# A change to a kernel

A Trainium2 kernel in raw Bass. Each change is traced through the code before it is run; then its result is given, and at the end why.

## The inputs

From the reference program:

~~~python
kernel_name = 'mk_hybrid_d1_jaxref_r8_6e7c26'
~~~

The reference program's inputs, by name, type and shape:

~~~text
L0_attn_a_x: float32 [32, 256, 128]
L0_attn_a_Wq: float32 [128, 128]
L0_attn_a_bq: float32 [128]
L0_attn_a_Wk: float32 [128, 128]
L0_attn_a_bk: float32 [128]
L0_attn_a_Wv: float32 [128, 128]
L0_attn_a_bv: float32 [128]
L0_attn_a_Wo: float32 [128, 128]
L0_attn_a_bo: float32 [128]
L0_attn_b_w_q: float32 [128, 128]
L0_attn_b_s_q: float32 []
L0_attn_b_b_q: float32 [128]
L0_attn_b_w_k: float32 [128, 128]
L0_attn_b_s_k: float32 []
L0_attn_b_b_k: float32 [128]
L0_attn_b_w_v: float32 [128, 128]
L0_attn_b_s_v: float32 []
L0_attn_b_b_v: float32 [128]
L0_attn_b_w_o: float32 [128, 128]
L0_attn_b_s_o: float32 []
L0_attn_b_b_o: float32 [128]
L0_ffn_W: float32 [128, 128]
L0_ffn_b: float32 [128]
L0_ffn_lora_down: float32 [4, 100]
L0_ffn_lora_up: float32 [50, 4]
L0_ffn_down_aux: float32 [100, 128]
L0_ffn_up_aux: float32 [128, 50]
~~~

## The kernel

This version passes the check below.

~~~python
import concourse.bass as bass
from concourse import mybir
from contextlib import ExitStack
TURNS, HALF = 64, 32
T, C, H, D = 256, 128, 16, 8
TT = T // 128
TERMS = [(0, 0), (0, 1), (0, 2), (1, 0), (1, 1), (2, 0)]
TERM_RUNS = [(0, 3), (1, 2), (2, 1)]
KMAX = 72
KALL = 74
SLOTS = H // 2
LN_EPS = 1e-5
FIRST, LAST = -5, TURNS + 3
UNROLL = 4
SEGMENTS = [(FIRST, 12, False), (7, 20, True), (27, 12, False), (39, 20, True), (59, 9, False)]
assert SEGMENTS[-1][0] + SEGMENTS[-1][1] - 1 == LAST
ST_BANK = [0, 1, 2] * 5 + [1]
ST_BEFORE = [max(j for j in range(-H, h) if ST_BANK[j % H] == ST_BANK[h]) for h in range(H)]
class Step:
    def __init__(self, c, i=None):
        self.c, self.i = c, i
    def has(self, off):
        return 0 <= self.c + off < TURNS
    def second(self, off):
        return self.c + off >= HALF
    def ring(self, off, size):
        return (self.c + off) % size
    def lin(self, per, off, extra=0):
        base = per * (self.c + off) + extra
        return base if self.i is None else self.i * (UNROLL * per) + base
def reach(eng, sem, n, per, off, extra=0):
    if per * (n.c + off) + extra > 0:
        eng.wait_ge(sem, n.lin(per, off, extra))
def reach_all(eng, n, *targets):
    values = [(sem, n.lin(per, off, extra)) for sem, per, off, extra in targets if per * (n.c + off) + extra > 0]
    if n.i is not None:
        values = [(sem, eng.to_reg(value)) for sem, value in values]
    for sem, value in values:
        eng.wait_ge(sem, value)
def steps(eng, body):
    for first, count, looped in SEGMENTS:
        if looped:
            with eng.Fori(0, count // UNROLL) as i:
                for u in range(UNROLL):
                    body(Step(first + u, i))
        else:
            for c in range(first, first + count):
                body(Step(c))
PACKS = {
    "pack_first": [("ident", 128, 128), ("wqT0", 128, 128), ("wkT0", 128, 128), ("cols0", 128, 3), ("cols1", 128, 3),
                   ("lo_downT", 100, 4), ("aux_down", 100, 128), ("lo_upT", 4, 50), ("aux_upT", 50, 128),
                   ("wfT", 128, 128)],
    "pack_second": [("cos_t", 128, 512), ("sin_t", 128, 512), ("wqT1", 128, 128), ("wkT1", 128, 128)]
                   + [(f"{w}{a}{r}", 128, 128) for a in range(2)
                      for w, r in (("wvT", ""), ("woT", ""), ("woP", 0), ("woP", 1))],
    "pack_rows": [("bo0", 128, 128), ("bo1", 128, 128), ("bf", 128, 128), ("scal", 128, 4)],
}
def build(nc, io, out):
    F32, BF16 = mybir.dt.float32, mybir.dt.bfloat16
    ALU, ACT, AX = mybir.AluOpType, mybir.ActivationFunctionType, mybir.AxisListType.X
    ctx = ExitStack()
    with ctx:
        def sb(name, shape, dt=F32):
            return ctx.enter_context(nc.sbuf_tensor(name, shape, dt))
        def sem(name):
            return ctx.enter_context(nc.semaphore(name))
        mid = nc.dram_tensor("mid", [HALF, T, C], F32, kind="Internal").ap()
        parts_dram = nc.dram_tensor("parts_dram", [2, 3, 2, 128, T], BF16, kind="Internal").ap()
        rsum_dram = nc.dram_tensor("rsum_dram", [128, 32], F32, kind="Internal").ap()
        packed = {}
        for name, fields in PACKS.items():
            tile = sb(name, [128, sum(width for _, _, width in fields)])
            at = 0
            for field, rows, width in fields:
                packed[field] = tile[0:rows, at:at + width]
                at += width
            packed[name] = tile[:, :]
        ident, wfT = packed["ident"], packed["wfT"]
        cos_t, sin_t = (packed[f].rearrange("p (w t) -> p w t", w=2) for f in ("cos_t", "sin_t"))
        wqT, wkT, wvT, woT, cols, bo_rows = ([packed[f"{f}{a}"] for a in range(2)]
                                             for f in ("wqT", "wkT", "wvT", "woT", "cols", "bo"))
        woP = [[packed[f"woP{a}{r}"] for r in range(2)] for a in range(2)]
        bf_rows, scal = packed["bf"], packed["scal"]
        lo_downT, aux_down, lo_upT, aux_upT = (packed[f] for f in ("lo_downT", "aux_down", "lo_upT", "aux_upT"))
        bv_rep = sb("bv_rep", [128, 2, 128])
        lo1 = sb("lo1", [4, 128])
        lo2 = sb("lo2", [50, 128])
        half_neg = sb("half_neg", [128, TT])
        xa = sb("xa", [128, 2, 2, TT, C])
        xr = sb("xr", [128, 2, 2, TT, C])
        x2 = sb("x2", [128, 2, 2, TT, C])
        xn = sb("xn", [128, TT, C])
        xnT = sb("xnT", [128, 4, T])
        qk_raw = sb("qk_raw", [128, 2, T])
        qk_swap = sb("qk_swap", [128, 2, T])
        qk_cos = sb("qk_cos", [128, 2, T])
        qk = sb("qk", [128, 2, 2, T])
        rest = sb("rest", [128, 2, T])
        part = sb("part", [128, 3, 2, T], BF16)
        qs = sb("qs", [KALL + 22, 4, H, T], BF16)
        ks = sb("ks", [KALL + 22, 4, H, T], BF16)
        mx = sb("mx", [128, 2, TT, H])
        mrow = sb("mrow", [H, 2, 2, T], BF16)
        vpad = sb("vpad", [128, 2, TT, 2, 8, 32])
        pt = sb("pt", [128, 4, 4, TT, T])
        o_sb = sb("o_sb", [128, 2, 2, T])
        rs = sb("rs", [128, 32])
        rinv = sb("rinv", [128, 32])
        rb = sb("rb", [128, 2, T])
        ctxn = sb("ctxn", [128, 2, T])
        xb = sb("xb", [128, TT, C])
        x1 = sb("x1", [128, TT, C])
        x1b = sb("x1b", [128, TT, C])
        x1n = sb("x1n", [128, TT, C])
        x1nT = sb("x1nT", [128, T])
        st1 = sb("st1", [128, TT, 6])
        mv1 = sb("mv1", [128, TT, 2])
        ve1 = sb("ve1", [128, TT])
        rstd1 = sb("rstd1", [128, TT])
        st2 = sb("st2", [128, TT, 6])
        mv2 = sb("mv2", [128, TT, 2])
        ve2 = sb("ve2", [128, TT])
        rstd2 = sb("rstd2", [128, TT])
        ps_st = ctx.enter_context(nc.psum_tensor("ps_st", [128, 3, TT, T], F32))
        ps_mx = ctx.enter_context(nc.psum_tensor("ps_mx", [128, 2, TT, T], F32))
        ps_pv = ctx.enter_context(nc.psum_tensor("ps_pv", [128, 2, T], F32))
        ps_small = ctx.enter_context(nc.psum_tensor("ps_small", [128, 2, 512], F32))
        consts_in, fill_in = sem("consts_in"), sem("fill_in")
        setup_pe, setup_dve, setup_pool = sem("setup_pe"), sem("setup_dve"), sem("setup_pool")
        xa_in = sem("xa_in")
        xr_in = sem("xr_in")
        x2_out = sem("x2_out")
        parts_out = sem("parts_out")
        stacks_in = sem("stacks_in")
        mrows_in = sem("mrows_in")
        rsum_in = sem("rsum_in")
        rinv_out = sem("rinv_out")
        rb_in = sem("rb_in")
        aggr1, aggr2 = sem("aggr1"), sem("aggr2")
        stats1, ve1_ok, rstd1_ok, xn_ok = sem("stats1"), sem("ve1_ok"), sem("rstd1_ok"), sem("xn_ok")
        xnT_ps, xnT_ok = sem("xnT_ps"), sem("xnT_ok")
        qk_ps, qk_ok, rope_a, rope_ok = sem("qk_ps"), sem("qk_ok"), sem("rope_a"), sem("rope_ok")
        part1_ok, part2_ok, rest_ok, parts_ok = sem("part1_ok"), sem("part2_ok"), sem("rest_ok"), sem("parts_ok")
        v_ps, v_ok = sem("v_ps"), sem("v_ok")
        mx_ps = sem("mx_ps")
        mx_ok = sem("mx_ok")
        mrow_ps, mrow1_ok, mrow2_ok = sem("mrow_ps"), sem("mrow1_ok"), sem("mrow2_ok")
        st_ps = sem("st_ps")
        exp_ok = sem("exp_ok")
        pv_ps = sem("pv_ps")
        o_ok, rinv_ok, norm_ok = sem("o_ok"), sem("rinv_ok"), sem("norm_ok")
        y_ps, xb_ok, x1_ok, x1b_ok = sem("y_ps"), sem("xb_ok"), sem("x1_ok"), sem("x1b_ok")
        stats2, ve2_ok, rstd2_ok, x1n_ok = sem("stats2"), sem("ve2_ok"), sem("rstd2_ok"), sem("x1n_ok")
        x1nT_ps, x1nT_ok = sem("x1nT_ps"), sem("x1nT_ok")
        z_ps, x2_ok = sem("z_ps"), sem("x2_ok")
        SMALL = {"xnT": (4, xnT_ok), "mrow": (1, mrow2_ok), "qk": (4, qk_ok), "x1nT": (-3, x1nT_ok),
                 "y": (-2, x1_ok), "v": (1, v_ok), "z": (-3, x2_ok)}
        ORDER = list(SMALL)
        def small(n, name, later=0):
            return ps_small[:, (n.c - later + ORDER.index(name)) % 2]
        def small_bank_free(eng, n, name):
            for at in range(ORDER.index(name) - 2, -3 * len(ORDER), -2):
                off, reader = SMALL[ORDER[at % len(ORDER)]]
                off += at // len(ORDER)
                if n.has(off):
                    return reach(eng, reader, n, 1, off + 1)
        block = ctx.enter_context(nc.Block())
        N_CONST = 16 * len(PACKS)
        N_FIXED = 10
        def pair_of(tensor, n, off):
            view = tensor.rearrange("(g two) (i p) c -> p g two i c", two=2, p=128)
            base = (n.c + off) // 2 % (HALF // 2)
            if n.i is None:
                return view[:, base]
            return view[:, bass.ds(n.i * (UNROLL // 2) + base, 1)].rearrange("p g two i c -> p (g two) i c")
        @block.sync
        def _(sp):
            sp.dma_start(xa[:, 0], pair_of(io["x"], Step(FIRST), -FIRST)).then_inc(xa_in, 16)
            sp.dma_start(packed["pack_first"], io["pack_first"]).then_inc(consts_in, 16)
            sp.dma_start(packed["pack_rows"], io["pack_rows"].partition_broadcast(128)).then_inc(consts_in, 16)
            rows = KALL - 48
            for stack, value in ((qs, 0), (ks, 1)):
                sp.dma_start(stack[48:KALL], io["fill"][value].partition_broadcast(rows)
                             .unsqueeze(1).broadcast_to((rows, 4, H * T))).then_inc(fill_in, 16)
            sp.dma_start(packed["pack_second"], io["pack_second"]).then_inc(consts_in, 16)
            def load_x(n, off, to, done):
                sp.dma_start(to[:, (n.c + off) // 2 % 2], pair_of(mid if n.second(off) else io["x"], n, off)
                             ).then_inc(done, 16)
            def step(n):
                load_xa, load_xr = n.c % 2 and n.has(5) and n.c > FIRST, n.c % 2 and n.has(-1)
                store = n.c % 2 and n.has(-4)
                waits = []
                if n.has(1):
                    waits += [(mrows_in, 32, 1, 0), (mrow1_ok, 1, 2, 0), (mrow2_ok, 1, 2, 0)]
                if load_xa:
                    waits += [(xa_in, 8, 5, 0), (xn_ok, 1, 3, 0)]
                    if n.second(5):
                        waits += [(x2_out, 8, 7 - HALF, 0)]
                if load_xr:
                    waits += [(xr_in, 8, -1, 0), (xb_ok, 1, -3, 0)]
                reach_all(sp, n, *waits)
                if n.has(1):
                    for i in range(2):
                        sp.dma_start(qs[KMAX + i:KMAX + i + 1, n.ring(1, 4)], mrow[:, n.ring(1, 2), i]
                                     ).then_inc(mrows_in, 16)
                if load_xa:
                    load_x(n, 5, xa, xa_in)
                if load_xr:
                    load_x(n, -1, xr, xr_in)
                waits = []
                if n.has(-1):
                    waits += [(rsum_in, 32, -1, 0), (o_ok, 1, 0, 0), (rinv_ok, 1, -1, 0)]
                if store:
                    waits += [(x2_out, 8, -5, 0), (x2_ok, 1, -3, 0)]
                reach_all(sp, n, *waits)
                if n.has(-1):
                    for i in range(2):
                        sp.dma_start(rs[64 * i:64 * i + 64, :], o_sb[16 + i:128:32, n.ring(-1, 2)]
                                     ).then_inc(rsum_in, 16)
                if store:
                    sp.dma_start(pair_of(out if n.second(-4) else mid, n, -5), x2[:, (n.c - 5) // 2 % 2]
                                 ).then_inc(x2_out, 16)
                if n.has(3):
                    reach_all(sp, n, (parts_ok, 1, 4, 0), (stacks_in, 96, 3, 0))
                    sp.dma_start(parts_dram[n.ring(3, 2)].rearrange("s w p t -> p (s w) t"),
                                 part[:, :, :, :].rearrange("p s w t -> p (s w) t")).then_inc(parts_out, 16)
                    reach_all(sp, n,
                              (parts_out, 16, 4, 0),
                              (st_ps, 16, 0, 0))
                    src = parts_dram[n.ring(3, 2)].rearrange("s w (d h) t -> s w d (h t)", d=D)
                    row = 0
                    for a, many in TERM_RUNS:
                        q_src = src[a:a + 1, 0].broadcast_to((many, D, H * T))
                        sp.dma_start(qs[row:row + many * D, n.ring(3, 4)], q_src).then_inc(stacks_in, 16)
                        sp.dma_start(ks[row:row + many * D, n.ring(3, 4)], src[0:many, 1]).then_inc(stacks_in, 16)
                        row += many * D
                if n.has(-1):
                    reach_all(sp, n, (rinv_ok, 1, 0, 0), (rb_in, 32, -1, 0))
                    sp.dma_start(rsum_dram, rinv[:, :]).then_inc(rinv_out, 16)
                    reach_all(sp, n, (rinv_out, 16, 0, 0), (norm_ok, 1, -1, 0))
                    back = rsum_dram.rearrange("(i j c) n -> i j (c n)", i=2, j=4)
                    for i in range(2):
                        sp.dma_start(rb[i:128:2], back[i].unsqueeze(1).broadcast_to((4, 16, 512))
                                     ).then_inc(rb_in, 16)
            steps(sp, step)
            sp.wait_ge(x2_out, 8 * TURNS)
        @block.gpsimd
        def _(pool):
            fixed = [(half_neg[:, :], -0.5), (vpad[:, :, :, :, :, :], 0.0)]
            fixed += [(vpad[:, ring, s, i, :, 16 + i:32:2], 1.0)
                      for i in range(2) for ring in range(2) for s in range(TT)]
            assert len(fixed) == N_FIXED
            for done, (place, value) in enumerate(fixed):
                nc.gpsimd.memset(place, value).then_inc(setup_pool, 1)
                pool.wait_ge(setup_pool, done + 1)
            pool.wait_ge(setup_dve, 5)
            def step(n):
                if n.has(-3):
                    reach(pool, ve2_ok, n, 1, -2)
                    nc.gpsimd.tensor_tensor(rstd2[:, :], ve2[:, :], half_neg[:, :], ALU.pow).then_inc(rstd2_ok, 1)
                if n.has(3):
                    now = qk[:, n.ring(3, 2)]
                    reach(pool, part1_ok, n, 1, 4)
                    nc.gpsimd.tensor_tensor(part[:, 1], now, part[:, 0], ALU.subtract)
                    nc.gpsimd.tensor_tensor(rest[:, :, :], now, part[:, 0], ALU.subtract).then_inc(rest_ok, 1)
                    reach(pool, rest_ok, n, 1, 4)
                    nc.gpsimd.tensor_tensor(part[:, 2], rest[:, :, :], part[:, 1], ALU.subtract).then_inc(parts_ok, 1)
                if n.has(-2):
                    reach(pool, rb_in, n, 32, -1)
                    reach(pool, y_ps, n, 1, -2)
                    nc.gpsimd.tensor_tensor(ctxn[:, :, :], o_sb[:, n.ring(-2, 2)], rb[:, :, :], ALU.mult
                                            ).then_inc(norm_ok, 1)
                    if n.c % 2 == 0:
                        reach(pool, xr_in, n, 8, 0)
                    reach(pool, x1_ok, n, 1, -2)
                    bias = bo_rows[int(n.second(-2))].unsqueeze(1).broadcast_to((128, TT, C))
                    nc.gpsimd.tensor_tensor(xb[:, :, :], xr[:, (n.c - 2) // 2 % 2, n.c % 2], bias, ALU.add
                                            ).then_inc(xb_ok, 1)
                if n.has(-3):
                    reach(pool, x2_ok, n, 1, -3)
                    nc.gpsimd.tensor_tensor(x1b[:, :, :], x1[:, :, :],
                                            bf_rows.unsqueeze(1).broadcast_to((128, TT, C)), ALU.add
                                            ).then_inc(x1b_ok, 1)
                if n.has(5):
                    reach(pool, ve1_ok, n, 1, 6)
                    nc.gpsimd.tensor_tensor(rstd1[:, :], ve1[:, :], half_neg[:, :], ALU.pow).then_inc(rstd1_ok, 1)
                if n.has(4) and not n.second(4):
                    reach(pool, qk_ok, n, 1, 5)
                    nc.gpsimd.tensor_tensor(qk_cos[:, :, :], qk_raw[:, :, :], cos_t, ALU.mult)
                    nc.gpsimd.tensor_tensor(qk_swap[:, :, :], qk_swap[:, :, :], sin_t, ALU.mult).then_inc(rope_a, 1)
                    reach(pool, rope_a, n, 1, 5)
                    nc.gpsimd.tensor_tensor(qk[:, n.ring(4, 2)], qk_cos[:, :, :], qk_swap[:, :, :], ALU.add
                                            ).then_inc(rope_ok, 1)
            steps(pool, step)
        @block.scalar
        def _(act):
            act.wait_ge(consts_in, N_CONST)
            act.wait_ge(setup_pool, N_FIXED)
            act.wait_ge(setup_dve, 5)
            def qk_out(n, w, half):
                src = small(n, "qk")[:, w * T:(w + 1) * T]
                if n.second(4):
                    return nc.scalar.activation(qk[:, n.ring(4, 2), w], src, ACT.Identity, scale=scal[:, w:w + 1],
                                                bias=cols[1][:, w:w + 1])
                if half == 0:
                    return nc.scalar.activation(qk_raw[:, w], src, ACT.Identity, bias=cols[0][:, w:w + 1])
                to, of = (slice(0, 64), slice(64, 128)) if half == 1 else (slice(64, 128), slice(0, 64))
                return nc.scalar.activation(qk_swap[to, w], src[of], ACT.Identity, bias=cols[0][of, w:w + 1])
            def step(n):
                for h in range(H):
                    if n.has(0):
                        u = h // 4
                        act.wait_ge(st_ps, n.lin(16, 0, h + 1))
                        if h % 4 == 0:
                            reach(act, pv_ps, n, 4, -1, u + 1)
                        nc.scalar.activation(pt[:, u, h % 4], ps_st[:, ST_BANK[h]], ACT.Exp,
                                             scale=float(D) ** -0.5).then_inc(exp_ok, 1)
                    if h == 1 and n.has(4):
                        reach(act, xnT_ps, n, 1, 5)
                        reach(act, v_ps, n, 1, 1)
                        nc.scalar.activation(xnT[:, n.ring(4, 4)], small(n, "xnT")[:, 0:T], ACT.Copy
                                             ).then_inc(xnT_ok, 1)
                    if h == 3 and n.has(1):
                        reach(act, mrow_ps, n, 1, 2)
                        reach(act, mrows_in, n, 32, 0)
                        nc.scalar.activation(mrow[:, n.ring(1, 2), 0], small(n, "mrow")[0:H, 0:T], ACT.Copy
                                             ).then_inc(mrow1_ok, 1)
                    if h == 4 and n.has(-1):
                        reach(act, pv_ps, n, 4, 0)
                        reach(act, norm_ok, n, 1, -2)
                        nc.scalar.activation(o_sb[:, n.ring(-1, 2)], ps_pv[:, :, :], ACT.Copy).then_inc(o_ok, 1)
                    if n.has(4) and n.second(4) and h == 5:
                        reach(act, qk_ps, n, 1, 5)
                        reach(act, parts_ok, n, 1, 3)
                        qk_out(n, 0, 0)
                        qk_out(n, 1, 0).then_inc(qk_ok, 1)
                    if n.has(4) and not n.second(4) and h in (5, 6, 8):
                        if h == 5:
                            reach(act, qk_ps, n, 1, 5)
                            reach(act, rope_ok, n, 1, 4)
                        lot = (5, 6, 8).index(h)
                        qk_out(n, 0, lot)
                        last = qk_out(n, 1, lot)
                        if lot == 2:
                            last.then_inc(qk_ok, 1)
                    if h == 7 and n.has(-3):
                        reach(act, x1nT_ps, n, 1, -2)
                        reach(act, z_ps, n, 1, -3)
                        nc.scalar.activation(x1nT[:, :], small(n, "x1nT")[:, 0:T], ACT.Copy).then_inc(x1nT_ok, 1)
                    if h == 13 and n.has(1):
                        reach(act, v_ps, n, 1, 2)
                        reach(act, pv_ps, n, 4, 0)
                        scale = scal[:, 2:3] if n.second(1) else 1.0
                        src = small(n, "v")[:, 0:TT * C].rearrange("p (s i h d) -> p s i h d", s=TT, i=2, h=8)
                        for i in range(2):
                            last = nc.scalar.activation(vpad[:, n.ring(1, 2), :, i, :, i:16:2], src[:, :, i],
                                                        ACT.Identity, scale=scale)
                        last.then_inc(v_ok, 1)
            steps(act, step)
        @block.vector
        def _(dve):
            dve.wait_ge(consts_in, N_CONST)
            dve.wait_ge(setup_pe, 1)
            nc.vector.tensor_copy(lo1[:, :], ps_small[0:4, 0, 0:128]).then_inc(setup_dve, 1)
            for a in range(2):
                nc.vector.tensor_copy(bv_rep[:, a], cols[a][:, 2:3].broadcast_to((128, 128)))
            dve.wait_ge(setup_pe, 2)
            nc.vector.tensor_copy(lo2[:, :], ps_small[0:50, 0, 0:128]).then_inc(setup_dve, 1)
            dve.wait_ge(setup_pe, 3)
            nc.vector.tensor_tensor(wfT, ps_small[:, 0, 0:128], wfT, ALU.add).then_inc(setup_dve, 1)
            dve.wait_ge(setup_pe, 4)
            nc.vector.tensor_tensor(bo_rows[0], ps_small[:, 0, 0:128], bo_rows[0], ALU.add).then_inc(setup_dve, 1)
            nc.vector.scalar_tensor_tensor(bo_rows[1], ps_small[:, 0, 128:256], scal[:, 3:4], bo_rows[1],
                                           ALU.mult, ALU.add).then_inc(setup_dve, 1)
            def statistics(x, stat, done):
                for i in range(TT):
                    last = nc.vector.bn_stats(stat[:, i, :], x[:, i, :])
                last.then_inc(done, 1)
            def variance(stat, mv, ve, n, off, stats_sem, aggr_sem, ve_sem):
                for i in range(TT):
                    last = nc.vector.bn_aggr(mv[:, i, :], stat[:, i, :])
                last.then_inc(aggr_sem, 1)
                reach(dve, aggr_sem, n, 1, off, 1)
                nc.vector.tensor_scalar(ve[:, :], mv[:, :, 1], LN_EPS, None, ALU.add).then_inc(ve_sem, 1)
            def tiles(bank):
                return bank[:, 0:TT * C].rearrange("p (i c) -> p i c", i=TT)
            def step(n):
                xa_now = xa[:, (n.c + 5) // 2 % 2, (n.c + 5) % 2]
                for h in range(H):
                    if h == 9 and n.has(5):
                        reach(dve, stats1, n, 1, 6)
                    if h == 15 and n.has(-2):
                        reach(dve, stats2, n, 1, -1)
                    if n.has(2):
                        if h == 0:
                            reach(dve, mrow_ps, n, 1, 1)
                        dve.wait_ge(mx_ps, n.lin(16, 2, h + 1))
                        nc.vector.tensor_reduce(mx[:, n.ring(2, 2), :, h], ps_mx[:, h % 2], AX, ALU.max,
                                                negate=True).then_inc(mx_ok, 1)
                    if h == 0 and n.has(-4):
                        reach(dve, x1b_ok, n, 1, -3)
                        reach(dve, z_ps, n, 1, -3)
                        if n.c % 2 == 0:
                            reach(dve, x2_out, n, 8, -6)
                        nc.vector.tensor_tensor(x2[:, (n.c - 4) // 2 % 2, n.c % 2], tiles(small(n, "z", 1)),
                                                x1b[:, :, :], ALU.add).then_inc(x2_ok, 1)
                    if h == 0 and n.has(3):
                        if n.second(3):
                            reach(dve, qk_ok, n, 1, 4)
                        else:
                            reach(dve, rope_ok, n, 1, 4)
                        reach(dve, parts_out, n, 16, 3)
                        nc.vector.tensor_copy(part[:, 0], qk[:, n.ring(3, 2)]).then_inc(part1_ok, 1)
                    if h == 2 and n.has(-3):
                        reach(dve, rstd2_ok, n, 1, -2)
                        reach(dve, x1nT_ps, n, 1, -3)
                        for i in range(TT):
                            last = nc.vector.tensor_scalar(x1n[:, i], x1[:, i], mv2[:, i, 0:1], rstd2[:, i:i + 1],
                                                           ALU.subtract, ALU.mult)
                        last.then_inc(x1n_ok, 1)
                    if h == 4 and n.has(1):
                        reach(dve, mrow1_ok, n, 1, 2)
                        nc.vector.tensor_tensor(mrow[:, n.ring(1, 2), 1], small(n, "mrow")[0:H, 0:T],
                                                mrow[:, n.ring(1, 2), 0], ALU.subtract).then_inc(mrow2_ok, 1)
                    if h == 7 and n.has(5):
                        if n.c % 2:
                            reach(dve, xa_in, n, 8, 7)
                        statistics(xa_now, st1, stats1)
                    if h == 9 and n.has(5):
                        variance(st1, mv1, ve1, n, 5, stats1, aggr1, ve1_ok)
                    if h == 10 and n.has(-1):
                        reach(dve, rsum_in, n, 32, 0)
                        reach(dve, rinv_out, n, 16, -1)
                        nc.vector.reciprocal(rinv[:, :], rs[:, :]).then_inc(rinv_ok, 1)
                    if h == 12 and n.has(-2):
                        reach(dve, y_ps, n, 1, -1)
                        reach(dve, xb_ok, n, 1, -1)
                        reach(dve, x1b_ok, n, 1, -2)
                        y = tiles(small(n, "y"))
                        if n.second(-2):
                            nc.vector.scalar_tensor_tensor(x1[:, :, :], y, scal[:, 3:4], xb[:, :, :],
                                                           ALU.mult, ALU.add).then_inc(x1_ok, 1)
                        else:
                            nc.vector.tensor_tensor(x1[:, :, :], y, xb[:, :, :], ALU.add).then_inc(x1_ok, 1)
                    if h == 13 and n.has(-2):
                        reach(dve, x1_ok, n, 1, -1)
                        statistics(x1, st2, stats2)
                    if h == 14 and n.has(5):
                        reach(dve, rstd1_ok, n, 1, 6)
                        reach(dve, xnT_ps, n, 1, 5)
                        for i in range(TT):
                            last = nc.vector.tensor_scalar(xn[:, i], xa_now[:, i], mv1[:, i, 0:1], rstd1[:, i:i + 1],
                                                           ALU.subtract, ALU.mult)
                        last.then_inc(xn_ok, 1)
                    if h == 15 and n.has(-2):
                        variance(st2, mv2, ve2, n, -2, stats2, aggr2, ve2_ok)
            steps(dve, step)
        @block.tensor
        def _(pe):
            mm = nc.tensor.matmul
            pe.wait_ge(consts_in, N_CONST)
            mm(ps_small[0:4, 0, 0:128], lo_downT, aux_down, start=True, stop=True).then_inc(setup_pe, 1)
            pe.wait_ge(setup_dve, 1)
            mm(ps_small[0:50, 0, 0:128], lo_upT, lo1[:, :], start=True, stop=True).then_inc(setup_pe, 1)
            pe.wait_ge(setup_dve, 2)
            mm(ps_small[:, 0, 0:128], lo2[:, :], aux_upT, start=True, stop=True).then_inc(setup_pe, 1)
            pe.wait_ge(setup_dve, 3)
            for a in range(2):
                last = mm(ps_small[:, 0, a * 128:a * 128 + 128], bv_rep[:, a], woT[a], start=True, stop=True)
            last.then_inc(setup_pe, 1)
            pe.wait_ge(setup_dve, 5)
            pe.wait_ge(fill_in, 32)
            pe.wait_ge(setup_pool, N_FIXED)
            def key_major_scores(n, h):
                if h == 0:
                    reach(pe, mrows_in, n, 32, 1)
                reach(pe, exp_ok, n, 16, 0, ST_BEFORE[h] + 1)
                r = n.ring(0, 4)
                for s in range(TT):
                    last = mm(ps_st[:, ST_BANK[h], s], ks[0:KALL, r, h, s * 128:s * 128 + 128],
                              qs[0:KALL, r, h, :], start=True, stop=True)
                last.then_inc(st_ps, 1)
            def token_major_scores(n, h):
                if h == 0:
                    reach(pe, stacks_in, n, 96, 3)
                r = n.ring(2, 4)
                reach(pe, mx_ok, n, 16, 2, h - 1)
                for i in range(TT):
                    last = mm(ps_mx[:, h % 2, i], qs[0:KMAX, r, h, i * 128:i * 128 + 128],
                              ks[0:KMAX, r, h, :], start=True, stop=True)
                last.then_inc(mx_ps, 1)
            def times_v(n, off, u, s):
                i, r = u % 2, u // 2
                if s == 0:
                    reach(pe, exp_ok, n, 16, off, 4 * u + 4)
                    if u == 0:
                        reach(pe, v_ok, n, 1, off + 1)
                        reach(pe, o_ok, n, 1, off)
                for j in range(4):
                    last = mm(ps_pv[32 * j:32 * j + 32, r], vpad[:, n.ring(off, 2), s, i, r * 4 + j, :],
                              pt[:, u, j, s], start=(i == 0 and s == 0), stop=(i == 1 and s == 1))
                if s == 1:
                    last.then_inc(pv_ps, 1)
            def small_product(n, name):
                off, _ = SMALL[name]
                if not n.has(off):
                    return
                bank, a = small(n, name), int(n.second(off))
                small_bank_free(pe, n, name)
                if name == "xnT":
                    reach(pe, xn_ok, n, 1, 5)
                    for i in range(TT):
                        last = nc.tensor.transpose(bank[:, i * 128:i * 128 + 128], xn[:, i], ident)
                    last.then_inc(xnT_ps, 1)
                if name == "mrow":
                    reach(pe, mx_ok, n, 16, 2)
                    for i in range(TT):
                        last = nc.tensor.transpose(bank[0:H, i * 128:i * 128 + 128], mx[:, n.ring(1, 2), i, :], ident)
                    last.then_inc(mrow_ps, 1)
                if name == "qk":
                    reach(pe, xnT_ok, n, 1, 5)
                    for w, weight in enumerate((wqT, wkT)):
                        last = mm(bank[:, w * T:(w + 1) * T], weight[a], xnT[:, n.ring(4, 4)], start=True, stop=True)
                    last.then_inc(qk_ps, 1)
                if name == "x1nT":
                    reach(pe, x1n_ok, n, 1, -2)
                    for i in range(TT):
                        last = nc.tensor.transpose(bank[:, i * 128:i * 128 + 128], x1n[:, i], ident)
                    last.then_inc(x1nT_ps, 1)
                if name == "y":
                    reach(pe, norm_ok, n, 1, -1)
                    for i in range(TT):
                        for r in range(2):
                            last = mm(bank[:, i * C:i * C + C], ctxn[:, r, i * 128:i * 128 + 128], woP[a][r],
                                      start=(r == 0), stop=(r == 1))
                    last.then_inc(y_ps, 1)
                if name == "v":
                    for i in range(TT):
                        last = mm(bank[:, i * C:i * C + C], xnT[:, n.ring(1, 4), i * 128:i * 128 + 128], wvT[a],
                                  start=True, stop=True)
                    last.then_inc(v_ps, 1)
                if name == "z":
                    reach(pe, x1nT_ok, n, 1, -2)
                    for i in range(TT):
                        last = mm(bank[:, i * C:i * C + C], x1nT[:, i * 128:i * 128 + 128], wfT,
                                  start=True, stop=True)
                    last.then_inc(z_ps, 1)
            AT_SLOT = {0: "xnT", 1: "mrow", 2: "qk", 3: "x1nT", 5: "y", 6: "v", 7: "z"}
            def step(n):
                for k in range(SLOTS):
                    for h in (2 * k, 2 * k + 1):
                        if n.has(0):
                            key_major_scores(n, h)
                        if h % 2 == 0 and k in AT_SLOT:
                            small_product(n, AT_SLOT[k])
                        if n.has(2):
                            token_major_scores(n, h)
                    if k >= 2 and n.has(0):
                        times_v(n, 0, (k - 2) // 2, k % 2)
                    if k < 2 and n.has(-1):
                        times_v(n, -1, 3, k)
            steps(pe, step)
def kernel(**inputs):
    import numpy as np
    import concourse.bacc as bacc
    from concourse.bass_utils import run_bass_kernel_spmd
    g = {k: np.asarray(v) for k, v in inputs.items()}
    a, b, f = "L0_attn_a_", "L0_attn_b_", "L0_ffn_"
    names = [(a + "Wq", a + "Wk", a + "Wv", a + "Wo", a + "bq", a + "bk", a + "bv", a + "bo"),
             (b + "w_q", b + "w_k", b + "w_v", b + "w_o", b + "b_q", b + "b_k", b + "b_v", b + "b_o")]
    qk_order = np.array([8 * h + d for d in range(8) for h in range(16)])
    head = lambda i, r, j: 4 * (2 * r + i) + j
    v_order = np.array([8 * head(i, r, j) + d for i in range(2) for r in range(2) for j in range(4) for d in range(8)])
    inv_freq = (1.0 / 10000.0 ** (np.arange(0, 8, 2, dtype=np.float32) / 8)).astype(np.float32)
    angle = np.arange(256, dtype=np.float32)[None, :] * inv_freq[:, None]
    cos_t = np.repeat(np.cos(angle), 16, axis=0)
    sin_t = np.repeat(np.sin(angle), 16, axis=0)
    cos_t = np.concatenate([cos_t, cos_t]).astype(np.float32)
    sin_t = np.concatenate([-sin_t, sin_t]).astype(np.float32)
    fields = {
        "ident": np.eye(128, dtype=np.float32),
        "cos_t": np.concatenate([cos_t, cos_t], axis=1), "sin_t": np.concatenate([sin_t, sin_t], axis=1),
        "wfT": g[f + "W"].T, "lo_downT": g[f + "lora_down"].T, "aux_down": g[f + "down_aux"],
        "lo_upT": g[f + "lora_up"].T, "aux_upT": g[f + "up_aux"].T, "bf": g[f + "b"],
        "scal": np.stack([g[b + "s_q"], g[b + "s_k"], g[b + "s_v"], g[b + "s_o"]]).reshape(4),
    }
    for n, (wq, wk, wv, wo, bq, bk, bv, bo) in enumerate(names):
        fields[f"wqT{n}"] = g[wq][qk_order].T
        fields[f"wkT{n}"] = g[wk][qk_order].T
        fields[f"wvT{n}"] = g[wv][v_order].T
        fields[f"woT{n}"] = g[wo].T
        fields[f"cols{n}"] = np.stack([g[bq][qk_order], g[bk][qk_order], g[bv]], axis=1)
        fields[f"bo{n}"] = g[bo]
        for r in range(2):
            padded = np.zeros((128, 128), np.float32)
            for i in range(2):
                for j in range(4):
                    padded[32 * j + i:32 * j + 16:2] = g[wo].T[8 * head(i, r, j):8 * head(i, r, j) + 8]
            fields[f"woP{n}{r}"] = padded
    arrays = {"x": g[a + "x"],
              "fill": np.stack([np.zeros(H * T), np.ones(H * T)]).astype(mybir.dt.np(mybir.dt.bfloat16))}
    for name, pack in PACKS.items():
        if name == "pack_rows":
            arrays[name] = np.concatenate([fields[field] for field, _, _ in pack])
            continue
        tile = np.zeros((128, sum(width for _, _, width in pack)), np.float32)
        at = 0
        for field, rows, width in pack:
            tile[0:rows, at:at + width] = fields[field]
            at += width
        arrays[name] = tile
    arrays = {f"in_{k}": np.ascontiguousarray(v) for k, v in arrays.items()}
    nc = bacc.Bacc("TRN2", target_bir_lowering=False, num_devices=1)
    io = {k[3:]: nc.dram_tensor(k, v.shape, mybir.dt.from_np(v.dtype), kind="ExternalInput").ap()
          for k, v in arrays.items()}
    out = nc.dram_tensor("out", (32, 256, 128), mybir.dt.float32, kind="ExternalOutput").ap()
    build(nc, io, out)
    r = run_bass_kernel_spmd(nc, [arrays], core_ids=[0])
    return r.results[0]["out"]
~~~

## The check

Each version is built for the chip and then run in the instruction-level simulator with its race detector on. The run must end, and the outputs must be finite and agree with the reference within bounds. A version can fail by a data race, a semaphore race, a deadlock, NaN or inf, wrong values, a read of memory that it has not written, or a refusal by the build. The simulator fills memory that was never written with NaN and refuses most reads of bytes that still belong to an earlier tile. The race detector takes semaphore waits and drains, with what follows from them, as order. Queue order serves between TensorE's matmuls and transposes, except in the row-tile case below; on another engine it does not order a compute instruction's write after an earlier compute instruction's read, whatever the distance. It also counts as data races, when nothing orders them, two engines on one PSUM bank and 32-partition quadrant, reads included; two matmuls from different row tiles of one tiling mode into one bank and quadrant; and two Pool instructions in which different Q7 cores both read or both write the same 16 partitions, the cores being counted from each operand's start partition. A wait on an engine's compute instruction covers its earlier compute instructions. Most reads of SBUF or PSUM bytes last written under another tensor's name are refused, padding included.

## Change 1, to the kernel above

~~~diff
--- before.py
+++ after.py
@@ -140,7 +140,7 @@
         stats1, ve1_ok, rstd1_ok, xn_ok = sem("stats1"), sem("ve1_ok"), sem("rstd1_ok"), sem("xn_ok")
         xnT_ps, xnT_ok = sem("xnT_ps"), sem("xnT_ok")
         qk_ps, qk_ok, rope_a, rope_ok = sem("qk_ps"), sem("qk_ok"), sem("rope_a"), sem("rope_ok")
-        part1_ok, part2_ok, rest_ok, parts_ok = sem("part1_ok"), sem("part2_ok"), sem("rest_ok"), sem("parts_ok")
+        rest_ok, parts_ok = sem("rest_ok"), sem("parts_ok")
         v_ps, v_ok = sem("v_ps"), sem("v_ok")
         mx_ps = sem("mx_ps")
         mx_ok = sem("mx_ok")
@@ -190,6 +190,10 @@
                 load_xa, load_xr = n.c % 2 and n.has(5) and n.c > FIRST, n.c % 2 and n.has(-1)
                 store = n.c % 2 and n.has(-4)
                 waits = []
+                if n.has(3):
+                    reach_all(sp, n, (parts_ok, 1, 4, 0), (stacks_in, 96, 3, 0))
+                    sp.dma_start(parts_dram[n.ring(3, 2)].rearrange("s w p t -> p (s w) t"),
+                                 part[:, :, :, :].rearrange("p s w t -> p (s w) t")).then_inc(parts_out, 16)
                 if n.has(1):
                     waits += [(mrows_in, 32, 1, 0), (mrow1_ok, 1, 2, 0), (mrow2_ok, 1, 2, 0)]
                 if load_xa:
@@ -209,7 +213,7 @@
                     load_x(n, -1, xr, xr_in)
                 waits = []
                 if n.has(-1):
-                    waits += [(rsum_in, 32, -1, 0), (o_ok, 1, 0, 0), (rinv_ok, 1, -1, 0)]
+                    waits += [(rsum_in, 32, -1, 0), (o_ok, 2, 0, 0), (rinv_ok, 1, -1, 0)]
                 if store:
                     waits += [(x2_out, 8, -5, 0), (x2_ok, 1, -3, 0)]
                 reach_all(sp, n, *waits)
@@ -221,9 +225,6 @@
                     sp.dma_start(pair_of(out if n.second(-4) else mid, n, -5), x2[:, (n.c - 5) // 2 % 2]
                                  ).then_inc(x2_out, 16)
                 if n.has(3):
-                    reach_all(sp, n, (parts_ok, 1, 4, 0), (stacks_in, 96, 3, 0))
-                    sp.dma_start(parts_dram[n.ring(3, 2)].rearrange("s w p t -> p (s w) t"),
-                                 part[:, :, :, :].rearrange("p s w t -> p (s w) t")).then_inc(parts_out, 16)
                     reach_all(sp, n,
                               (parts_out, 16, 4, 0),
                               (st_ps, 16, 0, 0))
@@ -260,7 +261,10 @@
                     nc.gpsimd.tensor_tensor(rstd2[:, :], ve2[:, :], half_neg[:, :], ALU.pow).then_inc(rstd2_ok, 1)
                 if n.has(3):
                     now = qk[:, n.ring(3, 2)]
-                    reach(pool, part1_ok, n, 1, 4)
+                    if n.second(3):
+                        reach(pool, qk_ok, n, 1, 4)
+                    else:
+                        reach(pool, rope_ok, n, 1, 4)
                     nc.gpsimd.tensor_tensor(part[:, 1], now, part[:, 0], ALU.subtract)
                     nc.gpsimd.tensor_tensor(rest[:, :, :], now, part[:, 0], ALU.subtract).then_inc(rest_ok, 1)
                     reach(pool, rest_ok, n, 1, 4)
@@ -289,7 +293,9 @@
                     nc.gpsimd.tensor_tensor(qk_cos[:, :, :], qk_raw[:, :, :], cos_t, ALU.mult)
                     nc.gpsimd.tensor_tensor(qk_swap[:, :, :], qk_swap[:, :, :], sin_t, ALU.mult).then_inc(rope_a, 1)
                     reach(pool, rope_a, n, 1, 5)
-                    nc.gpsimd.tensor_tensor(qk[:, n.ring(4, 2)], qk_cos[:, :, :], qk_swap[:, :, :], ALU.add
+                    nc.gpsimd.tensor_tensor(qk[:, n.ring(4, 2)], qk_cos[:, :, :], qk_swap[:, :, :], ALU.add)
+                    reach(pool, parts_out, n, 16, 4)
+                    nc.gpsimd.tensor_tensor(part[:, 0], qk_cos[:, :, :], qk_swap[:, :, :], ALU.add
                                             ).then_inc(rope_ok, 1)
             steps(pool, step)
         @block.scalar
@@ -297,14 +303,15 @@
             act.wait_ge(consts_in, N_CONST)
             act.wait_ge(setup_pool, N_FIXED)
             act.wait_ge(setup_dve, 5)
-            def qk_out(n, w, half):
+            def qk_out(n, w, lot):
                 src = small(n, "qk")[:, w * T:(w + 1) * T]
                 if n.second(4):
-                    return nc.scalar.activation(qk[:, n.ring(4, 2), w], src, ACT.Identity, scale=scal[:, w:w + 1],
+                    to = part[:, 0, w] if lot == 1 else qk[:, n.ring(4, 2), w]
+                    return nc.scalar.activation(to, src, ACT.Identity, scale=scal[:, w:w + 1],
                                                 bias=cols[1][:, w:w + 1])
-                if half == 0:
+                if lot == 0:
                     return nc.scalar.activation(qk_raw[:, w], src, ACT.Identity, bias=cols[0][:, w:w + 1])
-                to, of = (slice(0, 64), slice(64, 128)) if half == 1 else (slice(64, 128), slice(0, 64))
+                to, of = (slice(0, 64), slice(64, 128)) if lot == 1 else (slice(64, 128), slice(0, 64))
                 return nc.scalar.activation(qk_swap[to, w], src[of], ACT.Identity, bias=cols[0][of, w:w + 1])
             def step(n):
                 for h in range(H):
@@ -325,23 +332,26 @@
                         reach(act, mrows_in, n, 32, 0)
                         nc.scalar.activation(mrow[:, n.ring(1, 2), 0], small(n, "mrow")[0:H, 0:T], ACT.Copy
                                              ).then_inc(mrow1_ok, 1)
+                    if h == 12 and n.has(0):
+                        reach(act, pv_ps, n, 4, 0, 2)
+                        reach(act, norm_ok, n, 1, -1)
+                        nc.scalar.activation(o_sb[:, n.ring(0, 2), 0], ps_pv[:, 0], ACT.Copy).then_inc(o_ok, 1)
                     if h == 4 and n.has(-1):
                         reach(act, pv_ps, n, 4, 0)
-                        reach(act, norm_ok, n, 1, -2)
-                        nc.scalar.activation(o_sb[:, n.ring(-1, 2)], ps_pv[:, :, :], ACT.Copy).then_inc(o_ok, 1)
-                    if n.has(4) and n.second(4) and h == 5:
-                        reach(act, qk_ps, n, 1, 5)
-                        reach(act, parts_ok, n, 1, 3)
-                        qk_out(n, 0, 0)
-                        qk_out(n, 1, 0).then_inc(qk_ok, 1)
-                    if n.has(4) and not n.second(4) and h in (5, 6, 8):
+                        nc.scalar.activation(o_sb[:, n.ring(-1, 2), 1], ps_pv[:, 1], ACT.Copy).then_inc(o_ok, 1)
+                    if n.has(4) and h in (5, 6, 8)[:2 if n.second(4) else 3]:
                         if h == 5:
                             reach(act, qk_ps, n, 1, 5)
-                            reach(act, rope_ok, n, 1, 4)
+                            if n.second(4):
+                                reach(act, parts_ok, n, 1, 3)
+                            else:
+                                reach(act, rope_ok, n, 1, 4)
+                        if n.second(4) and h == 6:
+                            reach(act, parts_out, n, 16, 4)
                         lot = (5, 6, 8).index(h)
                         qk_out(n, 0, lot)
                         last = qk_out(n, 1, lot)
-                        if lot == 2:
+                        if lot == (1 if n.second(4) else 2):
                             last.then_inc(qk_ok, 1)
                     if h == 7 and n.has(-3):
                         reach(act, x1nT_ps, n, 1, -2)
@@ -372,10 +382,10 @@
             nc.vector.tensor_tensor(bo_rows[0], ps_small[:, 0, 0:128], bo_rows[0], ALU.add).then_inc(setup_dve, 1)
             nc.vector.scalar_tensor_tensor(bo_rows[1], ps_small[:, 0, 128:256], scal[:, 3:4], bo_rows[1],
                                            ALU.mult, ALU.add).then_inc(setup_dve, 1)
-            def statistics(x, stat, done):
-                for i in range(TT):
-                    last = nc.vector.bn_stats(stat[:, i, :], x[:, i, :])
-                last.then_inc(done, 1)
+            def statistics(x, stat, done, tile):
+                last = nc.vector.bn_stats(stat[:, tile, :], x[:, tile, :])
+                if tile == TT - 1:
+                    last.then_inc(done, 1)
             def variance(stat, mv, ve, n, off, stats_sem, aggr_sem, ve_sem):
                 for i in range(TT):
                     last = nc.vector.bn_aggr(mv[:, i, :], stat[:, i, :])
@@ -387,7 +397,7 @@
             def step(n):
                 xa_now = xa[:, (n.c + 5) // 2 % 2, (n.c + 5) % 2]
                 for h in range(H):
-                    if h == 9 and n.has(5):
+                    if h == 6 and n.has(5):
                         reach(dve, stats1, n, 1, 6)
                     if h == 15 and n.has(-2):
                         reach(dve, stats2, n, 1, -1)
@@ -397,38 +407,33 @@
                         dve.wait_ge(mx_ps, n.lin(16, 2, h + 1))
                         nc.vector.tensor_reduce(mx[:, n.ring(2, 2), :, h], ps_mx[:, h % 2], AX, ALU.max,
                                                 negate=True).then_inc(mx_ok, 1)
-                    if h == 0 and n.has(-4):
-                        reach(dve, x1b_ok, n, 1, -3)
-                        reach(dve, z_ps, n, 1, -3)
-                        if n.c % 2 == 0:
-                            reach(dve, x2_out, n, 8, -6)
-                        nc.vector.tensor_tensor(x2[:, (n.c - 4) // 2 % 2, n.c % 2], tiles(small(n, "z", 1)),
-                                                x1b[:, :, :], ALU.add).then_inc(x2_ok, 1)
-                    if h == 0 and n.has(3):
-                        if n.second(3):
-                            reach(dve, qk_ok, n, 1, 4)
-                        else:
-                            reach(dve, rope_ok, n, 1, 4)
-                        reach(dve, parts_out, n, 16, 3)
-                        nc.vector.tensor_copy(part[:, 0], qk[:, n.ring(3, 2)]).then_inc(part1_ok, 1)
-                    if h == 2 and n.has(-3):
-                        reach(dve, rstd2_ok, n, 1, -2)
-                        reach(dve, x1nT_ps, n, 1, -3)
-                        for i in range(TT):
-                            last = nc.vector.tensor_scalar(x1n[:, i], x1[:, i], mv2[:, i, 0:1], rstd2[:, i:i + 1],
-                                                           ALU.subtract, ALU.mult)
-                        last.then_inc(x1n_ok, 1)
                     if h == 4 and n.has(1):
                         reach(dve, mrow1_ok, n, 1, 2)
                         nc.vector.tensor_tensor(mrow[:, n.ring(1, 2), 1], small(n, "mrow")[0:H, 0:T],
                                                 mrow[:, n.ring(1, 2), 0], ALU.subtract).then_inc(mrow2_ok, 1)
-                    if h == 7 and n.has(5):
-                        if n.c % 2:
+                    if h in (2, 3) and n.has(-3):
+                        if h == 2:
+                            reach(dve, rstd2_ok, n, 1, -2)
+                            reach(dve, x1nT_ps, n, 1, -3)
+                        last = nc.vector.tensor_scalar(x1n[:, h - 2], x1[:, h - 2], mv2[:, h - 2, 0:1],
+                                                       rstd2[:, h - 2:h - 1], ALU.subtract, ALU.mult)
+                        if h == 3:
+                            last.then_inc(x1n_ok, 1)
+                    if h in (1, 5) and n.has(5):
+                        if h == 1 and n.c % 2:
                             reach(dve, xa_in, n, 8, 7)
-                        statistics(xa_now, st1, stats1)
-                    if h == 9 and n.has(5):
+                        statistics(xa_now, st1, stats1, h // 4)
+                    if h == 6 and n.has(5):
                         variance(st1, mv1, ve1, n, 5, stats1, aggr1, ve1_ok)
-                    if h == 10 and n.has(-1):
+                    if h in (10, 11) and n.has(5):
+                        if h == 10:
+                            reach(dve, rstd1_ok, n, 1, 6)
+                            reach(dve, xnT_ps, n, 1, 5)
+                        last = nc.vector.tensor_scalar(xn[:, h - 10], xa_now[:, h - 10], mv1[:, h - 10, 0:1],
+                                                       rstd1[:, h - 10:h - 9], ALU.subtract, ALU.mult)
+                        if h == 11:
+                            last.then_inc(xn_ok, 1)
+                    if h == 9 and n.has(-1):
                         reach(dve, rsum_in, n, 32, 0)
                         reach(dve, rinv_out, n, 16, -1)
                         nc.vector.reciprocal(rinv[:, :], rs[:, :]).then_inc(rinv_ok, 1)
@@ -442,18 +447,19 @@
                                                            ALU.mult, ALU.add).then_inc(x1_ok, 1)
                         else:
                             nc.vector.tensor_tensor(x1[:, :, :], y, xb[:, :, :], ALU.add).then_inc(x1_ok, 1)
-                    if h == 13 and n.has(-2):
-                        reach(dve, x1_ok, n, 1, -1)
-                        statistics(x1, st2, stats2)
-                    if h == 14 and n.has(5):
-                        reach(dve, rstd1_ok, n, 1, 6)
-                        reach(dve, xnT_ps, n, 1, 5)
-                        for i in range(TT):
-                            last = nc.vector.tensor_scalar(xn[:, i], xa_now[:, i], mv1[:, i, 0:1], rstd1[:, i:i + 1],
-                                                           ALU.subtract, ALU.mult)
-                        last.then_inc(xn_ok, 1)
+                    if h in (13, 14) and n.has(-2):
+                        if h == 13:
+                            reach(dve, x1_ok, n, 1, -1)
+                        statistics(x1, st2, stats2, h - 13)
                     if h == 15 and n.has(-2):
                         variance(st2, mv2, ve2, n, -2, stats2, aggr2, ve2_ok)
+                    if h == 15 and n.has(-3):
+                        reach(dve, x1b_ok, n, 1, -2)
+                        reach(dve, z_ps, n, 1, -2)
+                        if n.c % 2:
+                            reach(dve, x2_out, n, 8, -5)
+                        nc.vector.tensor_tensor(x2[:, (n.c - 3) // 2 % 2, (n.c - 3) % 2], tiles(small(n, "z")),
+                                                x1b[:, :, :], ALU.add).then_inc(x2_ok, 1)
             steps(dve, step)
         @block.tensor
         def _(pe):
@@ -495,7 +501,8 @@
                     reach(pe, exp_ok, n, 16, off, 4 * u + 4)
                     if u == 0:
                         reach(pe, v_ok, n, 1, off + 1)
-                        reach(pe, o_ok, n, 1, off)
+                    if u % 2 == 0:
+                        reach(pe, o_ok, n, 2, off, r - 1)
                 for j in range(4):
                     last = mm(ps_pv[32 * j:32 * j + 32, r], vpad[:, n.ring(off, 2), s, i, r * 4 + j, :],
                               pt[:, u, j, s], start=(i == 0 and s == 0), stop=(i == 1 and s == 1))
~~~

### Trace

1. Hunks in order.
 - Semaphores: `part1_ok` and `part2_ok` are removed.
 - sync: the `part` to `parts_dram` DMA with its `reach_all` moves to the head of the step. The `rsum` wait becomes `(o_ok, 2, 0, 0)`.
 - gpsimd: the splits wait on `qk_ok`/`rope_ok`. `part[:, 0]` is written by a second add after `reach(pool, parts_out, n, 16, 4)`, and that add carries `rope_ok`.
 - scalar: `qk_out` writes `qk` in lot 0 and `part[:, 0]` in lot 1 for the second half. The `o_sb` copy is split into half 0 at `h == 12` and half 1 at `h == 4` of the next step.
 - vector: `statistics`, `xn`, `x1n` and `rinv` are spread over other `h`. `x2` moves from `h == 0` of step c to `h == 15` of step c-1. The cast to `part[:, 0]` is gone.
 - tensor: the `ps_pv` wait becomes `reach(pe, o_ok, n, 2, off, r - 1)` for even u.

2. sync, parts. Step c waits `parts_ok` ≥ c+4 and `stacks_in` ≥ 96(c+3) before writing `parts_dram` slot (c+3)%2. Its last readers, the stack loads of turn c+1, lie within the first 96(c+2), so the slot is free. Could the earlier position block? At c = 0 the DMA needs Pool's `parts_ok` 4, which needs `rope_ok` 4 from step -1. Pool's wait `parts_out` 16(c+4) at step c is met by this same step's DMA, whose data comes from an earlier Pool instruction of the step. No cycle.

3. Pool, `part` and `rest`. Is the overwrite of `part[:, 1]` and `rest` ordered after the earlier reads? In step c the wait is `rope_ok` ≥ c+4. That increment came after Pool waited `parts_out` 16(c+3) in step c-1, so turn c+2 has left `part`, and `parts_ok` for it covers the `rest` read. In the second half `qk_ok` c+4 follows the scalar engine's `parts_out` 16(c+3). At the change of layer, c = 28, lot 0 waits `parts_ok` 31 (turn 30 split, so its `qk` slot is free) and lot 1 waits `parts_out` 512 (turns 0 to 31 stored). The `qk` add itself stands behind `rope_a`, which covers Pool's earlier reads. All these Pool operands start at partition 0, so the cores agree. Closed.

4. `qk_cos`/`qk_swap` are now read once more, by the `part[:, 0]` add. The next writer of `qk_swap` is the scalar engine behind `rope_ok` c+4, now on that last add. Pool's next `qk_cos` write is behind `qk_ok`. Closed. BF16 output in SBUF from Pool or ScalarE has no objection in the Trainium skill.

5. vector, `x2`. In step c turn c-3 is formed from `small(n, "z")`, bank c%2; the old code at step c+1 used `later=1`, the same bank. For odd c the wait is `x2_out` ≥ 8(c-5); the slot's earlier pair, turns c-7 and c-6, is within it. The store at odd c waits `x2_ok` ≥ c-3, met at `h == 15` of step c-1. The last: c = 66 forms turn 63, and c = 67 stores it. Does `z` at PE k = 7 wait on something behind `h == 15`? It wants `x1_ok` c-1 from `h == 12` and `x1nT_ok` from scalar `h == 7`; both come first. No deadlock.

6. vector, the rest. `stats1` is counted at `h == 5` and waited at `h == 6`; `aggr1` is waited before `ve1`. `rstd1` comes from Pool late in step c, after `norm`, whose `rb_in` 32(c-1) comes from SP step c-1 and so from `rinv` at `h == 9` of step c-1. That is ahead of `h == 10` of step c. The `x1n` reads at `h` 2 and 3 precede the `x1` write at 12, which waits `y_ps`; PE passed `x1n_ok` before `y`. Closed.

7. `o_ok` counts. Step c adds one at `h == 4` (turn c-1, half 1), reaching 2c, and one at `h == 12` (turn c, half 0), reaching 2c+1. SP's 2c therefore means that both halves of turn c-1 are in `o_sb`. `o_sb` half 0 of turn c waits `norm_ok` c-1, so turn c-2 is done. Half 1 of turn c-1, at step c, needs `norm_ok` c-2, which the `h == 12` wait of step c-1 gave. The SBUF side closes.

8. `ps_pv` side. `ps_pv` is `[128, 2, T]` F32: 2 × 256 × 4 = 2048 bytes per partition. `ps_st` takes 3 × 2048, `ps_mx` 2 × 2048 and `ps_small` 2 × 2048, so 3 + 2 + 1 + 2 = 8 banks, and `ps_pv` is exactly one bank. Its two halves r = 0 and r = 1 share that bank in every quadrant.

9. Is a copy of one half ordered against matmuls into the other half? PE, step c:
 - u = 0 (r = 0, k = 2): waits `exp_ok` 16c+4, `v_ok` c+1, `o_ok` 2c-1.
 - u = 2 (r = 1, k = 6): waits `exp_ok` 16c+12, `o_ok` 2c.
 Scalar, step c:
 - `h == 4`, after exp 4: waits `pv_ps` 4c, reads `ps_pv[:, 1]` of turn c-1, raises `o_ok` to 2c.
 - `h == 12`, after exp 12: waits `pv_ps` 4c+2, reads `ps_pv[:, 0]`, raises `o_ok` to 2c+1.
 With c = 1: u = 0 needs `o_ok` 1, given at `h == 12` of step 0, and `exp_ok` 20, given by exp 3 of step 1. The read of half 1 of turn 0 comes later, after exp 4, and raises `o_ok` to 2. Nothing makes u = 0 wait for 2.

10. Could another wait in PE close it? Before u = 0, PE runs `key_major_scores` 4 and 5. `ST_BANK[4]` = 1, so its earlier head is 1 and `exp_ok` 16c+2; for head 5 it is 16c+3. `small_product` qk waits `xnT_ok`, set at scalar `h == 1`, and its bank waits are on `xnT_ok` too. `token_major_scores` waits on `mx_ok`. None follows the `h == 4` copy. The reverse order fails as well: the copy waits `pv_ps` 4c, which says only that turn c-1 is finished, not that u = 0 of turn c is. The matmul and the copy are unordered.

11. The same at u = 2, already with c = 0: PE needs `exp_ok` 12 and `o_ok` 0, while the copy of half 0 starts after exp 12 and waits `pv_ps` 2. Heads 12 and 13 are banks 0 and 1, with earlier heads 9 and 10, so `exp_ok` 10 and 11; `v` and the other small products do not wait for the copy. So PE writes half 1 while ScalarE reads half 0. The Trainium skill's PSUM page says that two engines on the same bank and quadrant collide even at disjoint columns, and asks for guarding by bank, not by address. The old wait `reach(pe, o_ok, n, 1, off)` with one whole copy gave that order; the new counts guard each half by address only.

12. `has_written`: u = 2's start clears bits after half 0's group has ended in PE order, so values are unaffected. The fault is one of ordering.

13. Weighing: the moves in steps 2 to 7 close by their waits, and neither a deadlock nor a wrong value shows. The split evacuation of the one-bank `ps_pv` leaves a ScalarE read unordered with TensorE writes, first at u = 2 of step 0 and again every turn. The waits lack this order on every schedule, so the forecast is a PSUM bank conflict reported as a data race.

Verdict before the run: it fails with a data race (chance of passing: 4 in 100).

### Result

The version deadlocked.

~~~text
DeadlockException: Deadlock detected!
simulate(): machine quiescent with 63 timeline(s) still parked — deadlock:
  core 0 I-1426: parked on SemWait { wait: SyncWait { sync_type: semaphore, id: 117, ant_name: Some("ve1_ok"), wait_mode: sem_ge_imm, wait_value: Some(5), wait_reg: None }, receive_overhead_ns: 35 }
  core 0 I-2169: parked on SemWait { wait: SyncWait { sync_type: semaphore, id: 128, ant_name: Some("v_ps"), wait_mode: sem_ge_imm, wait_value: Some(1), wait_reg: None }, receive_overhead_ns: 8 }
[cut]
~~~

## Trying a fix

One timeline waits for `ve1_ok` 5, Pool's wait at c = -1; another for `v_ps` 1, likely the scalar engine's at `h == 13` there. The message is cut. The vector engine raises `ve1_ok` to 5 at `h == 6`, but at `h == 1` it first waits `xa_in` 48. That load is sync's of step -1, held by the joint wait for `mrow2_ok` 1, which the vector engine gives only at `h == 4`. Moving the statistics from `h == 7` to `h == 1` closed this cycle. The load must go out before the mrow waits; reordering sync keeps the early statistics. Behind it stands the trace's bank race (steps 9 and 11): `o_ok` must reach 2c before u = 0 and 2c+1 before u = 2, so the extra term becomes `r`.

~~~diff
--- before.py
+++ after.py
@@ -195,10 +195,13 @@
                     sp.dma_start(parts_dram[n.ring(3, 2)].rearrange("s w p t -> p (s w) t"),
                                  part[:, :, :, :].rearrange("p s w t -> p (s w) t")).then_inc(parts_out, 16)
-                if n.has(1):
-                    waits += [(mrows_in, 32, 1, 0), (mrow1_ok, 1, 2, 0), (mrow2_ok, 1, 2, 0)]
                 if load_xa:
                     waits += [(xa_in, 8, 5, 0), (xn_ok, 1, 3, 0)]
                     if n.second(5):
                         waits += [(x2_out, 8, 7 - HALF, 0)]
+                    reach_all(sp, n, *waits)
+                    load_x(n, 5, xa, xa_in)
+                    waits = []
+                if n.has(1):
+                    waits += [(mrows_in, 32, 1, 0), (mrow1_ok, 1, 2, 0), (mrow2_ok, 1, 2, 0)]
                 if load_xr:
                     waits += [(xr_in, 8, -1, 0), (xb_ok, 1, -3, 0)]
@@ -208,6 +211,4 @@
                         sp.dma_start(qs[KMAX + i:KMAX + i + 1, n.ring(1, 4)], mrow[:, n.ring(1, 2), i]
                                      ).then_inc(mrows_in, 16)
-                if load_xa:
-                    load_x(n, 5, xa, xa_in)
                 if load_xr:
                     load_x(n, -1, xr, xr_in)
@@ -503,5 +504,5 @@
                         reach(pe, v_ok, n, 1, off + 1)
                     if u % 2 == 0:
-                        reach(pe, o_ok, n, 2, off, r - 1)
+                        reach(pe, o_ok, n, 2, off, r)
                 for j in range(4):
                     last = mm(ps_pv[32 * j:32 * j + 32, r], vpad[:, n.ring(off, 2), s, i, r * 4 + j, :],
~~~

The early load needs only `xa_in` 8(c+5), `xn_ok` c+3 and old stores, none of them behind `h == 1` of step c. On `ps_pv`, each copy now stands between its `pv_ps` wait and the next half's matmuls. The new wait at u = 2 could block, but heads 12 and 13 are issued before it, and `y` has already waited for `norm_ok` c-1. An unseen race in the moved vector work is the remaining risk; a pass is likely. Chance of passing: 88 in 100.

The patched version passed the check.

The run confirms the two repairs together: the cycle is gone and no bank race is reported (not run on a chip). It proves neither hunk alone. The first takes the load out from behind the mrow waits; the second adds an order that the bank rule needs. The early statistics and the split copy stay; given up is the overlap of each half's copy with the other half's matmuls. "needs only" is too narrow: the load also follows the parts waits, `parts_ok` c+4 and `stacks_in` 96(c+3).

## Why change 1 failed

The first rule is the code's own wait order: sync issues nothing past an unmet wait, so a load must not stand behind work that waits for that load. Before the change, `statistics` at `h == 7` followed `mrow2_ok` at `h == 4`. A chip would hang too: the Trainium skill's page on debugging hangs names unsatisfiable semaphore waits as a cause (not run).

The second is the bank rule of step 11, kept before by one copy of `ps_pv[:, :, :]` together with `reach(pe, o_ok, n, 1, off)`.

The trace in hindsight. Step 6 went wrong. It traced `stats1`, `aggr1` and `rstd1` but never the first wait of the moved block, `reach(dve, xa_in, n, 8, 7)`. Writing out sync's list at c = -1, `xa_in` 32, `xn_ok` 2, `mrow1_ok` 1 and `mrow2_ok` 1, would have shown the load waiting for the engine that waits for it. Step 2 asked about blocking, but only for the parts DMA and at c = 0. Step 13's "neither a deadlock" rests on those gaps.

The `ps_pv` conflict of steps 8 to 11 holds by the printed waits and the stated bank rule, but it needs step 0, which the failing run never completed, so no run shows it.

To carry over. When a wait moves earlier on an engine, list every wait that the awaited DMA's issuer makes before it, including those grouped in one `reach_all`, and check that none is met, directly or through other engines, by an instruction now behind the moved wait; do this at the first step where all the conditions hold.
